# Earlier group-3 and next-batch projection fills, a split output projection on the tensor engine, and a reordered scalar-engine step

A Trainium2 kernel in raw Bass, reviewed for correctness before it was run.

## The reference

~~~python
import numpy as np
import jax
import jax.numpy as jnp
def _softmax(x, axis=-1):
    return jax.nn.softmax(x, axis=axis)
def _gelu(x):
    return jax.nn.gelu(x, approximate=True)
def _silu(x):
    return jax.nn.silu(x)
def _sigmoid(x):
    return jax.nn.sigmoid(x)
def _layernorm(x, axis=-1, eps=1e-05):
    m = jnp.mean(x, axis=axis, keepdims=True)
    v = jnp.var(x, axis=axis, keepdims=True)
    return (x - m) / jnp.sqrt(v + eps)
def _scatter_add(tgt, idx, src, axis=0):
    return tgt.at[idx].add(src)
def _segment_sum(src, seg, n):
    return jax.ops.segment_sum(src, seg, n)
kernel_name = 'mk_recurrent_d1_jaxref_r4_8a5df0'
def setup_inputs(seed: int=0):
    np.random.seed(seed)
    _w = jnp.asarray
    def _L0_attn_setup():
        import jax, jax.numpy as jnp
        import numpy as np
        import math
        H = 16
        KV = 8
        D = 128
        HID = 512
        LAYER_IDX = 1
        LAMBDA_INIT = 0.8 - 0.6 * math.exp(-0.3 * LAYER_IDX)
        EPS = 1e-05
        key = jax.random.key(seed)
        ks = jax.random.split(key, 8)
        B, S = (2, 512)
        op_size = H * D + 2 * KV * D
        return {'hidden_states': jax.random.normal(ks[0], (B, S, HID), jnp.float32), 'Wqkv_w': jax.random.normal(ks[1], (op_size, HID), jnp.float32) * 0.02, 'Wqkv_b': jnp.zeros((op_size,), jnp.float32), 'lambda_q1': jax.random.normal(ks[2], (D,), jnp.float32) * 0.1, 'lambda_k1': jax.random.normal(ks[3], (D,), jnp.float32) * 0.1, 'lambda_q2': jax.random.normal(ks[4], (D,), jnp.float32) * 0.1, 'lambda_k2': jax.random.normal(ks[5], (D,), jnp.float32) * 0.1, 'subln_w': jnp.ones((2 * D,), jnp.float32), 'out_w': jax.random.normal(ks[6], (HID, H * D), jnp.float32) * 0.02, 'out_b': jnp.zeros((HID,), jnp.float32)}
    _L0_attn_in = _L0_attn_setup()
    def _L0_ffn_setup():
        import jax, jax.numpy as jnp
        import numpy as np
        BLOCK = 32
        FP4_MAX = 6.0
        FP4_EMAX = 2.0
        def _quant_dequant_mxfp4(x):
            shape = x.shape
            xb = x.reshape(*shape[:-1], shape[-1] // BLOCK, BLOCK)
            amax = jnp.max(jnp.abs(xb), axis=-1, keepdims=True)
            exp = jnp.floor(jnp.log2(jnp.maximum(amax, jnp.finfo(x.dtype).tiny))) - FP4_EMAX
            scale = jnp.where(amax > 0, jnp.exp2(exp), jnp.ones_like(amax))
            q = jnp.clip(xb / scale, -FP4_MAX, FP4_MAX)
            aq = jnp.abs(q)
            lsb = jnp.where(aq < 2.0, 0.5, jnp.where(aq < 4.0, 1.0, 2.0))
            qr = jnp.round(q / lsb) * lsb
            return (qr * scale).reshape(shape)
        key = jax.random.key(seed)
        k1, k2, k3 = jax.random.split(key, 3)
        B, S, K, N = (4, 512, 512, 512)
        inp = jax.random.normal(k1, (B, S, K), dtype=jnp.float32)
        weight = jax.random.normal(k2, (N, K), dtype=jnp.float32) * (1.0 / np.sqrt(K))
        bias = jax.random.normal(k3, (N,), dtype=jnp.float32) * 0.02
        return {'input': inp, 'weight': weight, 'bias': bias}
    _L0_ffn_in = _L0_ffn_setup()
    _d = {'L0_attn_hidden_states': _L0_attn_in['hidden_states'], 'L0_attn_Wqkv_w': _L0_attn_in['Wqkv_w'], 'L0_attn_Wqkv_b': _L0_attn_in['Wqkv_b'], 'L0_attn_lambda_q1': _L0_attn_in['lambda_q1'], 'L0_attn_lambda_k1': _L0_attn_in['lambda_k1'], 'L0_attn_lambda_q2': _L0_attn_in['lambda_q2'], 'L0_attn_lambda_k2': _L0_attn_in['lambda_k2'], 'L0_attn_subln_w': _L0_attn_in['subln_w'], 'L0_attn_out_w': _L0_attn_in['out_w'], 'L0_attn_out_b': _L0_attn_in['out_b'], 'L0_ffn_weight': _L0_ffn_in['weight'], 'L0_ffn_bias': _L0_ffn_in['bias']}
    _x0 = _d['L0_attn_hidden_states']
    _d['L0_attn_hidden_states'] = jax.random.normal(jax.random.fold_in(jax.random.key(seed), 1), (8, 512, 512), dtype=_x0.dtype)
    del _x0
    return _d
def reference(L0_attn_hidden_states, L0_attn_Wqkv_w, L0_attn_Wqkv_b, L0_attn_lambda_q1, L0_attn_lambda_k1, L0_attn_lambda_q2, L0_attn_lambda_k2, L0_attn_subln_w, L0_attn_out_w, L0_attn_out_b, L0_ffn_weight, L0_ffn_bias):
    def _L0_attn_ref(hidden_states, Wqkv_w, Wqkv_b, lambda_q1, lambda_k1, lambda_q2, lambda_k2, subln_w, out_w, out_b):
        import jax, jax.numpy as jnp
        import numpy as np
        import math
        H = 16
        KV = 8
        D = 128
        HID = 512
        LAYER_IDX = 1
        LAMBDA_INIT = 0.8 - 0.6 * math.exp(-0.3 * LAYER_IDX)
        EPS = 1e-05
        B, S, _ = hidden_states.shape
        qkv = hidden_states @ Wqkv_w.T + Wqkv_b
        q, k, v = jnp.split(qkv, [H * D, H * D + KV * D], axis=-1)
        q = q.reshape(B, S, H // 2, 2, D)
        k = k.reshape(B, S, KV // 2, 2, D)
        v = v.reshape(B, S, KV // 2, 2 * D)
        rep = H // KV
        k = jnp.repeat(k, rep, axis=2)
        v = jnp.repeat(v, rep, axis=2)
        scale = D ** (-0.5)
        causal = jnp.tril(jnp.ones((S, S), bool))
        neg = jnp.finfo(jnp.float32).min
        def attn_map(qi, ki):
            s = jnp.einsum('bqhd,bkhd->bhqk', qi, ki) * scale
            s = jnp.where(causal, s, neg)
            return jax.nn.softmax(s, axis=-1)
        p1 = attn_map(q[:, :, :, 0], k[:, :, :, 0])
        p2 = attn_map(q[:, :, :, 1], k[:, :, :, 1])
        lam1 = jnp.exp(jnp.sum(lambda_q1 * lambda_k1))
        lam2 = jnp.exp(jnp.sum(lambda_q2 * lambda_k2))
        lam = lam1 - lam2 + LAMBDA_INIT
        p = p1 - lam * p2
        o = jnp.einsum('bhqk,bkhe->bqhe', p, v)
        rms = jax.lax.rsqrt(jnp.mean(o * o, axis=-1, keepdims=True) + EPS)
        o = o * rms * subln_w
        o = o * (1.0 - LAMBDA_INIT)
        o = o.reshape(B, S, H * D)
        return o @ out_w.T + out_b
    def _L0_ffn_ref(input, weight, bias):
        import jax, jax.numpy as jnp
        import numpy as np
        BLOCK = 32
        FP4_MAX = 6.0
        FP4_EMAX = 2.0
        def _quant_dequant_mxfp4(x):
            shape = x.shape
            xb = x.reshape(*shape[:-1], shape[-1] // BLOCK, BLOCK)
            amax = jnp.max(jnp.abs(xb), axis=-1, keepdims=True)
            exp = jnp.floor(jnp.log2(jnp.maximum(amax, jnp.finfo(x.dtype).tiny))) - FP4_EMAX
            scale = jnp.where(amax > 0, jnp.exp2(exp), jnp.ones_like(amax))
            q = jnp.clip(xb / scale, -FP4_MAX, FP4_MAX)
            aq = jnp.abs(q)
            lsb = jnp.where(aq < 2.0, 0.5, jnp.where(aq < 4.0, 1.0, 2.0))
            qr = jnp.round(q / lsb) * lsb
            return (qr * scale).reshape(shape)
        orig_shape = input.shape
        a = _quant_dequant_mxfp4(input.reshape(-1, orig_shape[-1]))
        w = _quant_dequant_mxfp4(weight)
        out = jnp.einsum('mk,nk->mn', a, w) + bias
        return out.reshape(*orig_shape[:-1], weight.shape[0])
    x = L0_attn_hidden_states
    xn = _layernorm(x, axis=-1)
    s = _L0_attn_ref(xn, L0_attn_Wqkv_w, L0_attn_Wqkv_b, L0_attn_lambda_q1, L0_attn_lambda_k1, L0_attn_lambda_q2, L0_attn_lambda_k2, L0_attn_subln_w, L0_attn_out_w, L0_attn_out_b)
    g = _silu(_L0_ffn_ref(xn, L0_ffn_weight, L0_ffn_bias))
    x = x + s * g
    return x
_drawn_inputs = setup_inputs
def setup_inputs(seed=0):
    import zlib
    import numpy as np
    out = dict(_drawn_inputs(seed))
    spreads = {'L0_attn_Wqkv_b': (0.0, 0.1), 'L0_attn_subln_w': (1.0, 0.2), 'L0_attn_out_b': (0.0, 0.1)}
    factors = {'L0_attn_lambda_k1': 7.845, 'L0_attn_lambda_q2': 8.0, 'L0_ffn_bias': 8.0}
    for name, (base, spread) in spreads.items():
        noise = np.random.default_rng([zlib.crc32(name.encode()), seed]).standard_normal(out[name].shape)
        drawn = base * np.exp(spread * noise) if base else spread * noise
        out[name] = jnp.asarray(drawn.astype(out[name].dtype))
    for name, factor in factors.items():
        out[name] = (out[name] * factor).astype(out[name].dtype)
    return out
~~~

## The kernel before

This version passed the check below.

Parts that the change does not touch are left out, as marked.

~~~python
import math
from contextlib import ExitStack
import concourse.bass as bass
from concourse import mybir
F32 = mybir.dt.float32
F16 = mybir.dt.float16
BF16 = mybir.dt.bfloat16
I32 = mybir.dt.int32
ALU = mybir.AluOpType
ACT = mybir.ActivationFunctionType
AX = mybir.AxisListType
MAX_REDUCE = bass.bass_isa.ReduceOp.max
P = 128
B, S, HID = 8, 512, 512
NT = S // P
NC = HID // P
G = 4
CH = 4096
D = 128
E = 2 * D
QC, KC, VC = 0, 16, 24
OC = 16
STEPS = 8
NS = G * STEPS
LAYER = 1
LAMBDA_INIT = 0.8 - 0.6 * math.exp(-0.3 * LAYER)
EPS = 1e-5
HID_ROOT = math.sqrt(HID) * 1.001
EXP_MASK = 0x7F800000
X_SCALE = 16.0
ON_SCALE = 2.0 ** 11
SQ_SCALE = 2.0 ** -4 / ON_SCALE
MASKED = -2.0 ** 126
ROUND = (22 << 23) + (1 << 22)
QUANT = 6
QLINKS = 5
PREP = 2 + QUANT
FIRST_PREP, PREP_STEPS = 8, 4
PREP_AT = [(0, 0), (0, 1), (1, 2), (2, 0), (2, 1), (2, 2), (3, 2), (4, 2)]
PROJ = [("k", 0), ("k", 1), ("q", 0), ("q", 1), ("q", 2), ("q", 3), ("v", 0), ("v", 1)]
def schedule(has_prev, has_next):
    steps = [[] for _ in range(NS)]
    for g in (1, 2, 3):
        for s in range(STEPS):
            kind, j = PROJ[s]
            steps[(g - 1) * STEPS + s].append((kind, g, j))
    for k in range(NT):
        if has_prev:
            steps[2 * k + 1].append(("out", 0, k))
        first = STEPS if has_next else 3 * STEPS
        steps[first + 2 * k].append(("aT", 0, k))
        steps[first + 2 * k + 1].append(("ffn", 0, k))
    if not has_prev:
        for k in range(NT):
            steps[2 * k + 2].insert(0, ("wT", 0, k))
    if has_next:
        last = 3 * STEPS
        steps[last] += [("xT", 0, 0), ("xT", 0, 1)]
        steps[last + 1] += [("xT", 0, 2), ("xT", 0, 3)]
        at = [2, 2, 3, 4, 5, 6, 6, 7]
        for s, (kind, j) in zip(at, PROJ):
            steps[last + s].append((kind, 0, j))
    else:
        for k in range(NT - 1):
            steps[3 * STEPS + 2 * k + 3].append(("last", 0, k))
    return steps
def prep_share(s, slot):
    return [(k, op) for k in range(NT) for op in range(PREP)
            if PREP_AT[op] == (s - FIRST_PREP - PREP_STEPS * k, slot)]
def weight_share(s, slot):
    at = {(0, 0): (0, 1), (0, 1): (2,), (0, 2): (3,), (1, 2): (4, 5)}
    return [(s // 2, op) for op in at.get((s % 2, slot), ())] if s < 2 * NT else []
PROLOGUE = [("xT", 0, k) for k in range(NT)] + [(kind, 0, j) for kind, j in PROJ]
FILLS_0 = sum(map(len, schedule(False, True)))
FILLS_B = sum(map(len, schedule(True, True)))
assert len(PROLOGUE) % 2 == 0 and FILLS_0 % 2 == 0 and FILLS_B % 2 == 0
HI_B = sum(t[0] in ("q", "k", "xT") for s in schedule(True, True) for t in s)
HI_PRO = sum(t[0] in ("q", "k", "xT") for t in PROLOGUE)
WB = 2 * NC * G
OB = OC * HID // 512
SETUP_BANKS = 6
def setup_order():
    order = [("w", n) for n in range(8)] + [("fill", i) for i in range(NT)]
    i = NT
    for n in range(8, WB):
        order.append(("w", n))
        if n % 3 == 1:
            order.append(("fill", i))
            i += 1
    return order + [("fill", m) for m in range(i, len(PROLOGUE))] + [("o", n) for n in range(OB)]
class Part:
    def __init__(self, eng, b, has_prev=True, has_next=True):
        self.b, self.prev, self.next = b, has_prev, has_next
        looped = not isinstance(b, int)
        keep = eng.snap if looped else (lambda v: v)
        self.step0 = keep(b * NS)
        if looped:
            self.fill0 = keep(b * FILLS_B + (len(PROLOGUE) + FILLS_0 - FILLS_B))
        else:
            self.fill0 = len(PROLOGUE) + (FILLS_0 + (b - 1) * FILLS_B if b else 0)
        self.v0 = keep(b * 8 + 2)
        self.hi0 = keep(b * HI_B + HI_PRO)
        self.blk0 = keep(b * NT)
        self.steps = schedule(has_prev, has_next)
        self.order = [t for s in self.steps for t in s]
        self.first = [sum(map(len, self.steps[:s])) for s in range(NS)]
    def fill(self, kind, g, j):
        if kind in ("q", "k", "v") and g == 0 and self is not None:
            return self.fill0 + (PROJ.index((kind, j)) - len(PROJ))
        return self.fill0 + self.order.index((kind, g, j))
def build(nc, x_d, wqkv_d, bqkv_d, lq1_d, lk1_d, lq2_d, lk2_d, sub_d, ow_d, ob_d, fw_d, fb_d, out_d):
    x_v = x_d.rearrange("b (k p) h -> b p k h", p=P)
    out_v = out_d.rearrange("b (k p) h -> b p k h", p=P)
    ctx = ExitStack()
    with ctx:
        def sb(name, shape, dt):
            return ctx.enter_context(nc.sbuf_tensor(name, shape, dt))
        def sem(name):
            return ctx.enter_context(nc.semaphore(name))
        wqkv = sb("wqkv", [P, 2, NC, CH], F16)
        wout = sb("wout", [P, 2, OC, HID], F16)
        wffn = sb("wffn", [P, NC, HID], BF16)
        xT = sb("xT", [P, 2, NC, S], F16)
        heads = sb("heads", [P, 8192], F32)
        qkv = sb("qkv", [P, 8192], F32)
        oT = heads[:].bitcast(F16).rearrange("p (s c t) -> p s c t", s=2, c=OC)
        qkv16 = qkv[:].bitcast(F16).rearrange("p (u n) -> p u n", u=2)
        qT = [qkv16[:, u, 0:4096].rearrange("p (s c t) -> p s c t", s=2, c=4) for u in range(2)]
# ... lines 129 to 181 left out
        ps = ctx.enter_context(nc.psum_tensor("ps", [P, 8, 512], F32))
# ... lines 183 to 221 left out
        sq_done = sem("sq_done")
        l2_done = sem("l2_done")
        eps_done = sem("eps_done")
        var_done = sem("var_done")
# ... lines 226 to 228 left out
        oT_hi = sem("oT_hi")
        oT_lo = sem("oT_lo")
        fill_done = sem("fill_done")
        fill_hi = sem("fill_hi")
# ... lines 233 to 251 left out
        def wait(eng, s, value):
            if isinstance(value, int) and value <= 0:
                return
            eng.wait_ge(s, value)
# ... lines 256 to 270 left out
        def batches(eng, body):
            body(Part(eng, 0, has_prev=False))
            with eng.Fori(1, B - 1) as b:
                body(Part(eng, b))
            body(Part(eng, B - 1, has_next=False))
        @block.sync
        def _(sp):
# ... lines 278 to 283 left out
            sp.dma_start(xin[:], x_v[0]).then_inc(ld_x, 16)
            for n, v in enumerate((lq1_d, lk1_d, lq2_d, lk2_d)):
                sp.dma_start(pp[:, 0, n * D:(n + 1) * D], v.partition_broadcast(P)).then_inc(ld_lam, 16)
            for n in range(4):
# ... lines 288 to 302 left out
                sp.dma_start(xres[:], x_v[part, :, k, :]).then_inc(ld_res, 16)
                wait(sp, summed, blk0 + k + 1)
                sp.dma_start(out_v[part, :, k, :], res[:]).then_inc(res_free, 16)
            def body(part):
                wait(sp, fill_done, part.fill0 - len(PROJ))
                wait(sp, q_done, part.blk0 + (NT + NT) if part.prev else NT)
                if part.next:
                    sp.dma_start(xin[:], x_v[part.b + 1]).then_inc(ld_x, 16)
                if part.prev:
                    for k in range(NT):
                        store(part.b - 1, k, part.blk0 - NT)
            batches(sp, body)
            for k in range(NT):
                store(B - 1, k, (B - 1) * NT)
            sp.wait_ge(res_free, 16 + 16 * B * NT)
        @block.tensor
        def _(pe):
            mm, tr = nc.tensor.matmul, nc.tensor.transpose
            def split3(out, pairs):
                n = len(pairs)
                for j, ((ah, al), (bh, bl)) in enumerate(pairs):
                    mm(out, ah, bh, start=j == 0, stop=False)
                    mm(out, ah, bl, start=False, stop=False)
                    last = mm(out, al, bh, start=False, stop=j == n - 1)
                return last
            def fill(part, kind, g, j, n, parity):
                wait(pe, fill_free, n - 1)
                bank = fbank[parity]
                if kind in ("q", "k"):
                    c = chunk_of(kind, g, j)
                    ch = slice(c * P, (c + 1) * P)
                    last = split3(bank, [((wqkv[:, 0, a, ch], wqkv[:, 1, a, ch]), (xT[:, 0, a, :], xT[:, 1, a, :]))
                                         for a in range(NC)])
                elif kind == "v":
                    c = chunk_of(kind, g, 0)
                    ch = slice(c * P, (c + 2) * P)
                    for half in range(2):
                        tok = slice((2 * j + half) * P, (2 * j + half + 1) * P)
                        last = split3(bank[:, half * E:(half + 1) * E],
                                      [((xT[:, 0, a, tok], xT[:, 1, a, tok]), (wqkv[:, 0, a, ch], wqkv[:, 1, a, ch]))
                                       for a in range(NC)])
                elif kind == "xT":
                    for a in range(NC):
                        last = tr(bank[:, a * P:(a + 1) * P], xin[:, j, a * P:(a + 1) * P], ident[:])
                elif kind in ("aT", "wT"):
                    src = aq[:, j, :] if kind == "aT" else gate[:, j, :].bitcast(BF16)
                    for a in range(NC):
                        last = tr(bank.bitcast(BF16)[:, a * P:(a + 1) * P], src[:, a * P:(a + 1) * P], identb[:])
                elif kind == "ffn":
                    for a in range(NC):
                        last = mm(bank, aqT[:, a, :], wffn[:, a, :], start=a == 0, stop=a == NC - 1)
                else:
                    tok = slice(j * P, (j + 1) * P)
                    last = split3(bank, [((oT[:, 0, c, tok], oT[:, 1, c, tok]), (wout[:, 0, c, :], wout[:, 1, c, :]))
                                         for c in range(OC)])
                last.then_inc(fill_done, 1)
            def scores(g, s, step):
                i, h = s // 2, s % 2
                w = (i + 1) * P
                wait(pe, exp_done, step)
                for m in range(2):
                    q, k = qT[g % 2], kT[g % 2]
                    tok = slice(i * P, w)
                    out = sc_ps[:, m, 0:w]
                    qh, ql = q[:, 0, 2 * h + m, tok], q[:, 1, 2 * h + m, tok]
                    mm(out, qh, k[:, 0, m, 0:w], start=True, stop=False)
                    mm(out, qh, k[:, 1, m, 0:w], start=False, stop=False)
                    last = mm(out, ql, k[:, 0, m, 0:w], start=False, stop=True)
                last.then_inc(scores_done, 1)
            def transpose_o(s, step):
                h = s % 2
                wait(pe, on_done, step + 1)
                for e in range(2):
# ... lines 376 to 378 left out
            def attend(g, s, step):
                i = s // 2
                wait(pe, pT_hi, step + 1)
                wait(pe, pT_lo, step + 1)
                wait(pe, on_done, step - 1)
                v = vv[g % 2]
                split3(o_ps[s % 2], [((pT[:, 0, k * P:(k + 1) * P], pT[:, 1, k * P:(k + 1) * P]),
                                      (v[:, 0, k, :], v[:, 1, k, :])) for k in range(i + 1)])\
                    .then_inc(pv_done, 1)
            pe.wait_ge(consts, 10)
            pe.wait_ge(ld_small, 32)
            tr(ps[:, 7, 0:34], bnat, ident[0:34, 0:34]).then_inc(su_bT, 1)
            pe.wait_ge(su_link, 1)
            for kind, n in setup_order():
                if kind == "fill":
                    if n < NT:
                        pe.wait_ge(xn_done, n + 1)
                    elif n == NT:
                        pe.wait_ge(fill_free, NT)
                        pe.wait_ge(su_free, 8)
                    fill(None, *PROLOGUE[n], n, n % 2)
                    continue
                m = n + (WB if kind == "o" else 0)
                pe.wait_ge((ld_w if kind == "w" else ld_ow)[n // 2], 16)
                wait(pe, su_free, m - (SETUP_BANKS - 1))
                for c in range(4):
                    last = tr(setup_bank(m)[:, c * P:(c + 1) * P], slot(kind, n // 2)[:, n % 2, c * P:(c + 1) * P], ident[:])
                last.then_inc(su_pe, 1)
            pe.wait_ge(su_free, WB + OB)
            pe.wait_ge(fill_free, len(PROLOGUE) - 4)
            scores(0, 0, 0)
            def body(part):
                for s in range(NS):
                    g, r = s // STEPS, s % STEPS
                    step = part.step0 + s
                    if s + 1 < NS or part.next:
                        g1, r1 = (s + 1) // STEPS % G, (s + 1) % STEPS
                        if r1 < 2:
                            nxt = part.fill0 + (len(part.order) - len(PROJ)) if s + 1 == NS else \
                                part.fill("k", g1, 0)
                            if g1 == 0:
                                wait(pe, fill_free, nxt + (4 if r1 == 0 else 6))
                            else:
                                wait(pe, fill_free, part.fill("q", g1, 1 if r1 == 0 else 3) + 1)
                        scores(g1, r1, step + 1)
                    wait(pe, comb_done, step + 1)
                    for k in range(r // 2 + 1):
                        last = tr(pT_ps[:, k * P:(k + 1) * P], pp[:, 0, k * P:(k + 1) * P], ident[:])
                    last.then_inc(pT_done, 1)
                    for a, (kind, gg, j) in enumerate(part.steps[s]):
                        local = part.first[s] + a
                        if kind == "xT":
                            wait(pe, xn_done, part.blk0 + (NT + j + 1))
                        elif kind == "k" and gg == 0 and j == 0:
                            wait(pe, fill_free, part.fill0 + (part.order.index(("xT", 0, NT - 1)) + 1))
                        elif kind == "aT":
                            wait(pe, q_done, part.blk0 + (NT + j + 1))
                        elif kind == "wT":
                            wait(pe, q_done, NT + j + 1)
                        elif kind == "ffn":
                            wait(pe, fill_free, part.fill("aT", 0, j) + 1)
                        elif kind == "last":
                            wait(pe, oT_lo, part.pair0 + (G - 1) * NT + j + 1)
                        elif kind == "out":
                            wait(pe, oT_lo, part.pair0 - (NT - j - 1))
                        fill(part, kind, gg, j, part.fill0 + local, local % 2)
                    if r in (0, 4):
                        wait(pe, v_lo, part.v0 + (2 * g - 2 + (1 if r == 0 else 2)))
                    attend(g, r, step)
                    if s or part.prev:
                        if r % 2 == 1:
                            wait(pe, oT_lo, part.pair0 + (s - 1) // 2)
                        transpose_o((s - 1) % STEPS, step - 1)
            def with_pairs(part):
                part.pair0 = part.step0 // 2 if isinstance(part.step0, int) else pe.snap(part.b * (NS // 2))
                body(part)
            batches(pe, with_pairs)
            transpose_o(STEPS - 1, B * NS - 1)
            for k in range(NT - 1, NT):
                wait(pe, oT_lo, (B - 1) * (NS // 2) + (G - 1) * NT + k + 1)
                n = len(PROLOGUE) + FILLS_0 + (B - 2) * FILLS_B + len(sum(schedule(True, False), []))
                fill(None, "out", 0, k, n, n % 2)
        @block.scalar
        def _(act):
            run = nc.scalar.activation
            act.wait_ge(su_req, 1)
            run(lamv[:, 2:4], lamv[:, 0:2], ACT.Exp).then_inc(su_exp, 1)
            def squares(g):
                for t in range(4 * g, 4 * g + 4):
                    act.wait_ge(ld_w[t], 16)
                    for a in range(2):
                        c = tile_chunk(t) + a
                        last = run(wqkv[:, 0, :, c * P:(c + 1) * P], slot("w", t)[:, a, :].rearrange("p (a n) -> p a n", a=NC),
                                   ACT.Square, accum_out=amax[:, g, 2 * (t % 4) + a:2 * (t % 4) + a + 1])
                last.then_inc(su_sq, 1)
            def w_high(n):
                t, a = n // 2, n % 2
                act.wait_ge(su_scale, t // 4 + 1)
                act.wait_ge(su_pe, n + 1)
                c, col = tile_chunk(t) + a, 2 * (t % 4) + a
                run(wqkv[:, 0, :, c * P:(c + 1) * P], setup_bank(n).rearrange("p (a n) -> p a n", a=NC),
                    ACT.Copy, scale=scl[:, t // 4, col:col + 1]).then_inc(su_hi, 1)
            def o_squares():
                for t in range(8):
                    act.wait_ge(ld_ow[t], 16)
                    nb, c0 = t // 2, t % 2 * 8
                    last = run(wout[:, 0, c0:c0 + 8, nb * P:(nb + 1) * P],
                               slot("o", t).rearrange("p a (c n) -> p (a c) n", n=P), ACT.Square,
                               accum_out=oamax[:, t:t + 1])
                last.then_inc(su_sq, 1)
            def o_high(n):
                act.wait_ge(su_scale, G + 1)
                act.wait_ge(su_pe, WB + n + 1)
                nb, c0 = n // 4, n % 4 * 4
                v = setup_bank(WB + n).rearrange("p (c e n) -> p e c n", c=2, e=2)
                w = wout[:, 0, c0:c0 + 4, nb * P:(nb + 1) * P].rearrange("p (c e) n -> p e c n", e=2)
                for e in range(2):
                    last = run(w[:, e], v[:, e], ACT.Copy, scale=subs[:, e:e + 1])
                last.then_inc(su_hi, 1)
            def fill(part, kind, g, j, n, parity, nhi, nv, blk):
                bank = fbank[parity]
                if kind in ("q", "k"):
                    act.wait_ge(fill_done, n + 1)
                    run(dst(kind, g, j, 0), bank, ACT.Identity, bias=bsc[:, g, scol(kind, g, j):scol(kind, g, j) + 1])\
                        .then_inc(fill_hi, 1)
                elif kind == "xT":
                    act.wait_ge(fill_done, n + 1)
                    run(xT[:, 0, :, j * P:(j + 1) * P], bank.rearrange("p (a n) -> p a n", a=NC),
                        ACT.Copy, scale=X_SCALE).then_inc(fill_hi, 1)
                elif kind == "v":
                    act.wait_ge(fill_free, n + 1)
                    run(vv[g % 2][:, 0, 2 * j:2 * j + 2, :], v32[:], ACT.Copy).then_inc(v_hi, 1)
                elif kind == "ffn":
                    act.wait_ge(fill_free, n + 1)
                    run(t2[:], t1[:], ACT.Tanh, scale=0.5).then_inc(tanh_done, 1)
            def exps(g, s, step):
                w = (s // 2 + 1) * P
                wait(act, l2_done, step - 1)
                wait(act, ebias_done, step + 1)
                for m, done in ((1, exp2_done), (0, exp_done)):
                    c = 4 * g + 2 * (s % 2) + m
                    run(pp[:, m, 0:w], sc_ps[:, m, 0:w], ACT.Exp, bias=ebias[:, m:m + 1],
                        scale=ssc[:, c:c + 1], accum_out=psum_l[:, s % 2, m:m + 1]).then_inc(done, 1)
            def normalised(s, step):
                wait(act, norm_done, step + 1)
                run(on[:, s % 2, :], o_ps[s % 2], ACT.Copy, scale=norm[:, 2:3]).then_inc(on_done, 1)
            def heads_hi(g, i, pair):
                wait(act, oT_done, pair + 1)
                run(oT[:, 0, 4 * g:4 * g + 4, i * P:(i + 1) * P], oT_ps.rearrange("p (c n) -> p c n", c=4), ACT.Copy)\
                    .then_inc(oT_hi, 1)
            squares(0)
            for kind, n in setup_order():
                if kind == "fill":
                    fill(None, *PROLOGUE[n], n, n % 2, 0, 0, 0)
                elif kind == "w":
                    if n % 8 == 0:
                        squares(n // 8 + 1) if n < WB - 8 else o_squares()
                    w_high(n)
                else:
                    o_high(n)
            exps(0, 0, 0)
            def body(part):
                pair0 = part.step0 // 2 if isinstance(part.step0, int) else act.snap(part.b * (NS // 2))
                for s in range(NS):
                    g, r = s // STEPS, s % STEPS
                    step = part.step0 + s
                    w = (r // 2 + 1) * P
                    wait(act, pT_done, step + 1)
                    run(pT[:, 0, 0:w], pT_ps[:, 0:w], ACT.Copy, scale=sigma).then_inc(pT_hi, 1)
                    if s + 1 < NS or part.next:
                        exps((s + 1) // STEPS % G, (s + 1) % STEPS, step + 1)
                    if s or part.prev:
                        normalised((s - 1) % STEPS, step - 1)
                    for a, (kind, gg, j) in enumerate(part.steps[s]):
                        local = part.first[s] + a
                        fill(part, kind, gg, j, part.fill0 + local, local % 2, 0, 0, 0)
                    wait(act, pv_done, step + 1)
                    run(junk[:], o_ps[r % 2], ACT.Square, scale=SQ_SCALE, accum_out=sumsq[:, 0:1]).then_inc(sq_done, 1)
                    if (s or part.prev) and s % 2 == 0:
                        before = (s - 1) % NS
                        heads_hi(before // STEPS, before % STEPS // 2, pair0 + (s // 2 - 1))
            batches(act, body)
            normalised(STEPS - 1, B * NS - 1)
            heads_hi(G - 1, NT - 1, B * NS // 2 - 1)
        @block.vector
        def _(dve):
            ts, tt, stt = nc.vector.tensor_scalar, nc.vector.tensor_tensor, nc.vector.scalar_tensor_tensor
            links = [0]
            def link(ins):
                links[0] += 1
                ins.then_inc(su_link, 1)
                dve.wait_ge(su_link, links[0])
            def power_scale(out, value, power):
                link(ts(value, value, 2.0 ** -30, None, ALU.max))
                link(ts(value.bitcast(I32), value.bitcast(I32), EXP_MASK, None, ALU.bitwise_and))
                link(ts(out.bitcast(I32), value.bitcast(I32), -1.0, float((254 + power) << 23), ALU.mult, ALU.add))
            def quantise(op, src, out, n, base):
# ... lines 576 to 580 left out
                if op == 0:
                    ts(q1[:].bitcast(I32), src.bitcast(I32), EXP_MASK, None, ALU.bitwise_and).then_inc(q_link, 1)
                elif op == 1:
                    nc.vector.tensor_reduce(out=am[:, 0, :], in_=blk(src), axis=AX.X, op=ALU.max,
                                            apply_absolute_value=True).then_inc(q_link, 1)
                elif op == 2:
                    wait(dve, q_link, base + 2)
                    ts(bits[:, 1, :], bits[:, 0, :], EXP_MASK, None, ALU.bitwise_and).then_inc(q_link, 1)
                    wait(dve, q_link, base + 3)
                    ts(bits[:, 2, :], bits[:, 1, :], float(ROUND - (2 << 23)), None, ALU.add).then_inc(q_link, 1)
                elif op == 3:
                    wait(dve, q_link, base + 4)
                    stt(out=blk(q1[:].bitcast(I32)), in0=blk(q1[:].bitcast(I32)), scalar=float(ROUND),
                        in1=wide(bits[:, 2, :]), op0=ALU.add, op1=ALU.max).then_inc(step_done, 1)
                elif op == 4:
                    wait(dve, round_done, n + 1)
                    stt(out=blk(q2[:]), in0=wide(am[:, 1, :]), scalar=1.5, in1=blk(q2[:]), op0=ALU.mult,
# ... lines 598 to 609 left out
            def scales(g):
# ... lines 611 to 614 left out
                power_scale(scl[:, g, :], amax[:, g, :], 10)
                ts(bsc[:, g, :], bgrp[:, g, :], X_SCALE, None, ALU.mult)
                s4 = ssc[:, 4 * g:4 * g + 4]
                for m in range(4):
                    tt(s4[:, m:m + 1], scl[:, g, 2 + m:3 + m], scl[:, g, m % 2:m % 2 + 1], ALU.mult)
                ts(vbias[:, g, :], vbias[:, g, :], scl[:, g, 6:7], X_SCALE, ALU.mult, ALU.mult)
                link(ts(eg[:, g:g + 1], scl[:, g, 6:7], sigma, None, ALU.mult))
                tt(bsc[:, g, :], bsc[:, g, :], scl[:, g, :], ALU.mult).then_inc(su_scale, 1)
                nc.vector.reciprocal(s4, s4)
                link(tt(eg[:, g:g + 1], eg[:, g:g + 1], eg[:, g:g + 1], ALU.mult))
                ts(eg[:, g:g + 1], eg[:, g:g + 1], EPS * (X_SCALE / ON_SCALE) ** 2, None, ALU.mult)
                link(ts(s4, s4, float(D) ** -0.5 / X_SCALE ** 2, None, ALU.mult))
            def w_low(n):
                t, a = n // 2, n % 2
# ... lines 629 to 633 left out
            def o_scales():
                dve.wait_ge(su_sq, G + 1)
                nc.vector.tensor_reduce(out=otmp[:, 1:2], in_=bT[:, 32:34], axis=AX.X, op=ALU.max,
                                        apply_absolute_value=True)
                nc.vector.tensor_reduce(out=otmp[:, 0:1], in_=oamax[:, 0:8], axis=AX.X, op=ALU.max).then_inc(su_req, 1)
                dve.wait_ge(su_red, G + 1)
# ... lines 640 to 642 left out
                link(nc.vector.reciprocal(otmp[:, 6:7], otmp[:, 5:6]))
                ts(obias[:], obias[:], 0.5, None, ALU.mult)
                link(ts(cout, otmp[:, 6:7], 0.5 / ON_SCALE, None, ALU.mult))
            def o_low(n):
                dve.wait_ge(su_hi, WB + n + 1)
                nb, c0 = n // 4, n % 4 * 4
                v = setup_bank(WB + n).rearrange("p (c e n) -> p e c n", c=2, e=2)
                w = [wout[:, part, c0:c0 + 4, nb * P:(nb + 1) * P].rearrange("p (c e) n -> p e c n", e=2)
                     for part in range(2)]
                for e in range(2):
# ... lines 653 to 662 left out
            def lambdas():
                dve.wait_ge(su_exp, 1)
                link(tt(lamv[:, 4:5], lamv[:, 2:3], lamv[:, 3:4], ALU.subtract))
                link(ts(lamv[:, 5:6], lamv[:, 4:5], LAMBDA_INIT, None, ALU.add))
                link(ts(neglam, lamv[:, 5:6], -1.0, None, ALU.mult))
                link(tt(lamv[:, 6:7], lamv[:, 5:6], neglam, ALU.max))
                link(ts(lamv[:, 7:8], lamv[:, 6:7], float(S), 1.0, ALU.mult, ALU.add))
                power_scale(sigma, lamv[:, 7:8], 14)
            def prepare(k, op, n, loaded, quant, base):
                if op == 0:
                    if k == 0:
                        wait(dve, ld_x, loaded)
                    nc.vector.bn_stats(stats[:], xin[:, k, :]).then_inc(stat1, 1)
                elif op == 1:
                    wait(dve, stat1, n + 1)
                    nc.vector.memset(apart, 0.0)
                    nc.vector.bn_aggr(mv[:], stats[:]).then_inc(stat2, 1)
                else:
# ... lines 681 to 684 left out
                    quantise(op - 2, xin[:, k, :], aq[:, k, :], quant, base)
            def fill(kind, g, j, n, parity, nhi, nv, nout):
                bank = fbank[parity]
                if kind in ("q", "k"):
                    dve.wait_ge(fill_hi, nhi + 1)
                    c = scol(kind, g, j)
                    stt(out=dst(kind, g, j, 1), in0=bank, scalar=bsc[:, g, c:c + 1], in1=dst(kind, g, j, 0),
                        op0=ALU.add, op1=ALU.subtract).then_inc(fill_free, 1)
                elif kind == "xT":
                    dve.wait_ge(fill_hi, nhi + 1)
                    tok = slice(j * P, (j + 1) * P)
                    stt(out=xT[:, 1, :, tok], in0=bank.rearrange("p (a n) -> p a n", a=NC), scalar=X_SCALE,
                        in1=xT[:, 0, :, tok], op0=ALU.mult, op1=ALU.subtract).then_inc(fill_free, 1)
                elif kind == "v":
                    dve.wait_ge(fill_done, n + 1)
                    wait(dve, v_lo, nv)
                    tt(v32[:], bank.rearrange("p (a e) -> p a e", a=2),
                       vbias[:, g, :].unsqueeze(1).broadcast_to([P, 2, E]), ALU.add).then_inc(fill_free, 1)
                elif kind == "aT":
                    dve.wait_ge(fill_done, n + 1)
                    nc.vector.tensor_copy(aqT[:].rearrange("p a n -> p (a n)"), bank.bitcast(BF16)[:, 0:HID])\
                        .then_inc(fill_free, 1)
                elif kind == "wT":
                    dve.wait_ge(fill_done, n + 1)
                    nc.vector.tensor_copy(wffn[:, :, j * P:(j + 1) * P],
                                          bank.bitcast(BF16)[:, 0:HID].rearrange("p (a n) -> p a n", a=NC))\
                        .then_inc(fill_free, 1)
                elif kind == "ffn":
                    dve.wait_ge(fill_done, n + 1)
                    tt(t1[:], bank, fbias[:], ALU.add).then_inc(fill_free, 1)
                else:
                    dve.wait_ge(fill_done, n + 1)
                    wait(dve, res_free, nout)
                    stt(out=res[:], in0=bank, scalar=cout, in1=obias[:], op0=ALU.mult, op1=ALU.add)\
                        .then_inc(fill_free, 1)
            def gating(k, part):
                wait(dve, tanh_done, part.blk0 + (k + 1))
                if part.prev:
                    wait(dve, gated, part.blk0)
                stt(out=gate[:, k, :], in0=t2[:], scalar=1.0, in1=t1[:], op0=ALU.add, op1=ALU.mult)\
                    .then_inc(gate_done, 1)
            def maxima(g, s, step):
# ... lines 727 to 731 left out
                wait(dve, mask_done, step + 1)
                nc.vector.tensor_reduce(out=negmax[:], in_=sc_ps[:, :, 0:w], axis=AX.X, op=ALU.max, negate=True)\
                    .then_inc(max_done, 1)
                wait(dve, max_done, step + 1)
# ... lines 736 to 747 left out
            def heads_lo(g, i, pair):
                wait(dve, oT_hi, pair + 1)
                tok = slice(i * P, (i + 1) * P)
                tt(oT[:, 1, 4 * g:4 * g + 4, tok], oT_ps.rearrange("p (c n) -> p c n", c=4),
                   oT[:, 0, 4 * g:4 * g + 4, tok], ALU.subtract).then_inc(oT_lo, 1)
            for k in range(NT):
                wait(dve, xn_done, k)
# ... lines 755 to 761 left out
            for kind, n in setup_order():
                if kind == "fill":
                    kind, g, j = PROLOGUE[n]
                    fill(kind, g, j, n, n % 2, nhi, j, 0)
                    nhi += kind != "v"
                elif kind == "w":
                    if n % 8 == 0:
                        scales(n // 8)
                    w_low(n)
                    k, at = divmod(n - 8, 6)
                    if at in (0, 4) and 0 <= k < NT:
                        for op in range(2, PREP - 2) if at == 0 else range(PREP - 2, PREP):
                            prepare(k, op, k, 16, k, k * QLINKS)
                else:
# ... lines 776 to 780 left out
            def body(part):
                looped = not isinstance(part.b, int)
                pair0 = dve.snap(part.b * (NS // 2)) if looped else part.b * (NS // 2)
                quant0 = dve.snap(part.b * (QLINKS * NT) + 2 * QLINKS * NT) if looped else (part.b + 2) * QLINKS * NT
                def prepare_some(s, slot):
                    for k, op in weight_share(s, slot) if not part.prev else ():
                        if (k, op) == (0, 0):
                            dve.wait_ge(ld_fw, 16)
# ... lines 789 to 832 left out
        def _(pool):
# ... lines 834 to 899 left out
            def body(part):
                nv = 0
                for s in range(NS):
# ... lines 903 to 923 left out
                    l1 = psum_l[:, r % 2, 0:1]
                    pt(norm[:, 0:1], l1, l1, ALU.mult).then_inc(l2_done, 1)
                    wait(pool, l2_done, step + 1)
                    pt(norm[:, 3:4], norm[:, 0:1], eg[:, g:g + 1], ALU.mult).then_inc(eps_done, 1)
                    wait(pool, eps_done, step + 1)
# ... lines 929 to 936 left out
_INS = ["L0_attn_hidden_states", "L0_attn_Wqkv_w", "L0_attn_Wqkv_b", "L0_attn_lambda_q1", "L0_attn_lambda_k1",
        "L0_attn_lambda_q2", "L0_attn_lambda_k2", "L0_attn_subln_w", "L0_attn_out_w", "L0_attn_out_b",
        "L0_ffn_weight", "L0_ffn_bias"]
def kernel(**inputs):
# ... lines 941 to 946 left out
    for name in _INS:
        a = _np.ascontiguousarray(inputs[name])
        arrays[f"in_{name}"] = a
        args.append(nc.dram_tensor(f"in_{name}", a.shape, _mybir.dt.from_np(a.dtype), kind="ExternalInput").ap())
    args.append(nc.dram_tensor("out_x", (B, S, HID), F32, kind="ExternalOutput").ap())
# ... lines 952 to 955 left out
~~~

## The change

The change smooths the tensor engine's background work. Group 3's projections finish one step early, all four `xT` transposes for the next batch go into step 23, and the next batch's projections then run one per step. The output projection starts on the twelve head chunks of groups 0 to 2 and waits for group 3's heads only before the last four. On the scalar engine the normalisation of the previous step moves ahead of the next step's exponentials, and its `norm_done` wait takes over from the separate `l2_done` wait.

~~~diff
--- before.py
+++ after.py
@@ -40,10 +40,10 @@
 PROJ = [("k", 0), ("k", 1), ("q", 0), ("q", 1), ("q", 2), ("q", 3), ("v", 0), ("v", 1)]
 def schedule(has_prev, has_next):
     steps = [[] for _ in range(NS)]
     for g in (1, 2, 3):
-        for s in range(STEPS):
-            kind, j = PROJ[s]
+        at = range(STEPS) if g < 3 else (0, 0, 1, 2, 3, 4, 5, 6)
+        for s, (kind, j) in zip(at, PROJ):
             steps[(g - 1) * STEPS + s].append((kind, g, j))
     for k in range(NT):
         if has_prev:
             steps[2 * k + 1].append(("out", 0, k))
@@ -54,12 +54,10 @@
         for k in range(NT):
             steps[2 * k + 2].insert(0, ("wT", 0, k))
     if has_next:
         last = 3 * STEPS
-        steps[last] += [("xT", 0, 0), ("xT", 0, 1)]
-        steps[last + 1] += [("xT", 0, 2), ("xT", 0, 3)]
-        at = [2, 2, 3, 4, 5, 6, 6, 7]
-        for s, (kind, j) in zip(at, PROJ):
+        steps[last - 1] += [("xT", 0, k) for k in range(NT)]
+        for s, (kind, j) in enumerate(PROJ):
             steps[last + s].append((kind, 0, j))
     else:
         for k in range(NT - 1):
             steps[3 * STEPS + 2 * k + 3].append(("last", 0, k))
@@ -317,16 +315,16 @@
             sp.wait_ge(res_free, 16 + 16 * B * NT)
         @block.tensor
         def _(pe):
             mm, tr = nc.tensor.matmul, nc.tensor.transpose
-            def split3(out, pairs):
+            def split3(out, pairs, start=True, stop=True):
                 n = len(pairs)
                 for j, ((ah, al), (bh, bl)) in enumerate(pairs):
-                    mm(out, ah, bh, start=j == 0, stop=False)
+                    mm(out, ah, bh, start=start and j == 0, stop=False)
                     mm(out, ah, bl, start=False, stop=False)
-                    last = mm(out, al, bh, start=False, stop=j == n - 1)
+                    last = mm(out, al, bh, start=False, stop=stop and j == n - 1)
                 return last
-            def fill(part, kind, g, j, n, parity):
+            def fill(kind, g, j, n, parity, ready=0):
                 wait(pe, fill_free, n - 1)
                 bank = fbank[parity]
                 if kind in ("q", "k"):
                     c = chunk_of(kind, g, j)
@@ -352,10 +350,13 @@
                     for a in range(NC):
                         last = mm(bank, aqT[:, a, :], wffn[:, a, :], start=a == 0, stop=a == NC - 1)
                 else:
                     tok = slice(j * P, (j + 1) * P)
-                    last = split3(bank, [((oT[:, 0, c, tok], oT[:, 1, c, tok]), (wout[:, 0, c, :], wout[:, 1, c, :]))
-                                         for c in range(OC)])
+                    pairs = [((oT[:, 0, c, tok], oT[:, 1, c, tok]), (wout[:, 0, c, :], wout[:, 1, c, :]))
+                             for c in range(OC)]
+                    split3(bank, pairs[:OC - 4], stop=False)
+                    wait(pe, oT_lo, ready)
+                    last = split3(bank, pairs[OC - 4:], start=False)
                 last.then_inc(fill_done, 1)
             def scores(g, s, step):
                 i, h = s // 2, s % 2
                 w = (i + 1) * P
@@ -395,9 +396,9 @@
                         pe.wait_ge(xn_done, n + 1)
                     elif n == NT:
                         pe.wait_ge(fill_free, NT)
                         pe.wait_ge(su_free, 8)
-                    fill(None, *PROLOGUE[n], n, n % 2)
+                    fill(*PROLOGUE[n], n, n % 2)
                     continue
                 m = n + (WB if kind == "o" else 0)
                 pe.wait_ge((ld_w if kind == "w" else ld_ow)[n // 2], 16)
                 wait(pe, su_free, m - (SETUP_BANKS - 1))
@@ -436,13 +437,11 @@
                         elif kind == "wT":
                             wait(pe, q_done, NT + j + 1)
                         elif kind == "ffn":
                             wait(pe, fill_free, part.fill("aT", 0, j) + 1)
-                        elif kind == "last":
-                            wait(pe, oT_lo, part.pair0 + (G - 1) * NT + j + 1)
-                        elif kind == "out":
-                            wait(pe, oT_lo, part.pair0 - (NT - j - 1))
-                        fill(part, kind, gg, j, part.fill0 + local, local % 2)
+                        ready = part.pair0 + (G - 1) * NT + j + 1 if kind == "last" else \
+                            part.pair0 - (NT - j - 1) if kind == "out" else 0
+                        fill(kind, gg, j, part.fill0 + local, local % 2, ready)
                     if r in (0, 4):
                         wait(pe, v_lo, part.v0 + (2 * g - 2 + (1 if r == 0 else 2)))
                     attend(g, r, step)
                     if s or part.prev:
@@ -454,11 +453,10 @@
                 body(part)
             batches(pe, with_pairs)
             transpose_o(STEPS - 1, B * NS - 1)
             for k in range(NT - 1, NT):
-                wait(pe, oT_lo, (B - 1) * (NS // 2) + (G - 1) * NT + k + 1)
                 n = len(PROLOGUE) + FILLS_0 + (B - 2) * FILLS_B + len(sum(schedule(True, False), []))
-                fill(None, "out", 0, k, n, n % 2)
+                fill("out", 0, k, n, n % 2, (B - 1) * (NS // 2) + (G - 1) * NT + k + 1)
         @block.scalar
         def _(act):
             run = nc.scalar.activation
             act.wait_ge(su_req, 1)
@@ -512,9 +510,8 @@
                     act.wait_ge(fill_free, n + 1)
                     run(t2[:], t1[:], ACT.Tanh, scale=0.5).then_inc(tanh_done, 1)
             def exps(g, s, step):
                 w = (s // 2 + 1) * P
-                wait(act, l2_done, step - 1)
                 wait(act, ebias_done, step + 1)
                 for m, done in ((1, exp2_done), (0, exp_done)):
                     c = 4 * g + 2 * (s % 2) + m
                     run(pp[:, m, 0:w], sc_ps[:, m, 0:w], ACT.Exp, bias=ebias[:, m:m + 1],
@@ -544,12 +541,12 @@
                     step = part.step0 + s
                     w = (r // 2 + 1) * P
                     wait(act, pT_done, step + 1)
                     run(pT[:, 0, 0:w], pT_ps[:, 0:w], ACT.Copy, scale=sigma).then_inc(pT_hi, 1)
+                    if s or part.prev:
+                        normalised((s - 1) % STEPS, step - 1)
                     if s + 1 < NS or part.next:
                         exps((s + 1) // STEPS % G, (s + 1) % STEPS, step + 1)
-                    if s or part.prev:
-                        normalised((s - 1) % STEPS, step - 1)
                     for a, (kind, gg, j) in enumerate(part.steps[s]):
                         local = part.first[s] + a
                         fill(part, kind, gg, j, part.fill0 + local, local % 2, 0, 0, 0)
                     wait(act, pv_done, step + 1)
~~~

## The check

The check is the build for the chip, then a run in the instruction-level simulator with its race detector on. The run must end, and the outputs must be finite and agree with the reference within bounds. The ways it can end:

A. it passes
B. a data race: two accesses to the same memory (SBUF, PSUM or DRAM) that nothing orders, a PSUM bank conflict among them
C. a semaphore race: a wait that different increments can meet, or an increment or clear that is not ordered with a wait and can change what the wait sees
D. deadlock or hang: instructions wait on each other for ever, whether the build finds the cycle, the simulator stops, or the run times out
E. NaN or inf turns up in an output or on the way
F. wrong values: finite, but they differ from the reference by more than the check allows
G. a read of memory that was never written or still holds another tile's data, or an access out of bounds
H. the build refuses the kernel: no space, an operand or instruction that the hardware rules do not allow, or a check of the builder such as low-precision accumulation
I. the chip stops the program with an error

## The review, before the run

**Fill counts and bank parity.** Every schedule keeps its number of tasks.
- `FILLS_0` is 24+8+4+12 = 48 and `FILLS_B` is 24+4+8+12 = 48, so `fill0 = 12 + 48b` stays even and `local % 2` still names the right bank.
- `HI_B` stays 28.
- The last twelve fills are still four `xT` and then eight `PROJ`. That keeps `part.fill0 - len(PROJ)` on SP, `nxt = fill0 + 40`, and `fill("k", 0, 0)` correct.

**Scores against projections.**
- For group 3, q1 is issued at step 18 and q3 at step 20. They are needed at steps 23 and 24.
- For the next group 0, k0, k1, q0 and q1 are at steps 24 to 27, and `nxt + 4` is awaited at step 31. q3 is at step 29, and `nxt + 6` is awaited at the next step 0.

**Reuse of qT, kT and vv.**
- Group 3 writes half 1 from step 16. Group 1's last scores are issued at step 14 and its last attend at step 15.
- The next group 0 writes half 0 from step 24. Group 2's last scores are issued at step 22 and its last attend at step 23. The v fills come at steps 30 and 31.
- Each writer follows `fill_done` from a later, in-order PE instruction.

**xT and xin.** Group 3's last reader of `xT` is v1 at step 22. ACT overwrites `xT` only after `fill_done` of a step-23 transpose. k0 at step 24 waits for `xT` 3 to be freed. For k=3 the statistics run at step 20, and quantisation of the normalised `xin` starts at step 21, so `xn_done` is due before step 23. SP's reload still waits for the `xT` fills and for `q_done`.

**Four fills in one step.** `xT` 2 waits for DVE to free `xT` 0 within step 23. ACT reaches its fills after `exps(24)`, before it waits on `pv_done`. DVE needs only `fill_hi`. Batch 0's step 8 already had three fills (wT, k, aT) with the same in-step wait. A cycle would need hidden DVE code that waits on `attend(23)` between fills, and nothing shown suggests that. In the last batch step 23 is now empty; the visible loops enumerate the list, so they accept this.

**Split output projection.** The first twelve chunks are groups 0 to 2, pairs 0 to 11 of the batch.
- For `out`, PE already waited at the previous step 31 for `pair0_prev + 15`.
- For `last` at step 27 it waited at step 25 for `pair0 + 12`, exactly enough.
- Group 3's chunks follow `wait(pe, oT_lo, ready)` with the old values.
- `start` is set only on the first matmul and `stop` only on the last, and no other matmul enters the bank between. The Trainium skill's PSUM page says later matmuls without the first flag accumulate, so the sum is intact.
- Overwriting `oT` still trails: token block k is read at step 2k+1 and rewritten after the step 2k+2 transpose.

**Removed `l2_done` wait.** `exps(S+1)` overwrites `psum_l[(S+1)%2]`, last read by Pool at step S-1. ACT now first runs `normalised(S-1)`, which waits `norm_done >= S`. Pool waits `l2_done` and `eps_done` before it can finish that norm, so the read is ordered. At step 0 of batch 0 `normalised` is skipped, but the old wait was for 0 and slot 1 had no earlier reader.

**Reordered ACT step.** The norm of S-1 needs `sq_done` from ACT step S-1, which is already past, and does not need `exps(S+1)`. `on` is safe because `pT_done` for S follows `transpose_o(S-2)`. `o_ps` is guarded by `on_done`. `norm` is rewritten only for step S, whose `sq_done` comes after `normalised(S-1)` in ACT order.

**Build.** All three PE `fill` callers match the new signature, and `ready` is evaluated only for kinds that use it.

**Least trusted place.** The hidden DVE and Pool step bodies around step 23, and the unseen tail of Pool's norm chain.

A 86%, B 4%, C 1%, D 5%, E 0.5%, F 1.5%, G 0.5%, H 1%, I 0.5%

Forecast: A

## The result

The version passed the check.

## Which parts matter

Each of these was run through the same check:

- the change without its part at lines 356 to 357 (from `last = split3(bank, [((oT[:, 0, c, tok], oT[:, 1, c, tok]), (wout[:, 0`) of the kernel before: failed with a data race ("RaceCondition: Single-core race (core 0) / READ(heads) without proper synchronization with prior op WRITE(heads) which is Activation instruction #1803, but this READ is only synchronized with Activation instructions through #1801. / Prior Instruction I-7039 : ACT Activation wait:S[oT_done]>=125 out=[dt.float16@heads_set+6144:[[16384, 128], [512, 4], [1, 128]]] in=[dt.float32@ps_set+2560:[[4096, 128], [1, 512]], 0, 1, 0] func=ActivationFunctionType.Copy  update:S[oT_hi]++1")
- the change without its part at lines 399 to 444 (from `fill(None, *PROLOGUE[n], n, n % 2)`) of the kernel before: was refused by the build ("IndexError: list index out of range /   line 951, in kernel: build(nc, *args) /   line 316, in build: @block.tensor")

## Why

**Output projection against `oT`.** The first run with a part left out decides this place. It kept the unsplit projection while the call-site waits on `oT_lo` were already gone, and it failed with a data race on `heads`.

The reported write waits for `oT_done` 125, which is pair 124 = 7·16 + 12: last batch, group 3, token block 0. Its offset 6144 is 12·512, the first of group 3's four chunks.

The first fill that needs it is `("last", 0, 0)` at step 27. Before that fill, PE's latest `oT_lo` wait is at step 25, for `part.pair0 + (s - 1) // 2` = `pair0` + 12, which covers pairs 0 to 11 only. `wait(pe, oT_lo, ready)` with `ready` = `pair0` + 13 supplies the missing pair.

The other two `last` fills, and the final one after the loop, are one pair short in the same way. The final fill needs 128, and step 31 of the last batch waited for 127.

The `out` fills scheduled inside the batches are different. Block 0 needs `pair0` − 3, and the previous step 31 already waited for `pair0` − 1. Blocks 1 to 3 come after step 1's wait for `pair0`. By this count their `ready` is redundant, and the report names a pair that only `last` needs.

The early twelve chunks are safe by count. Block k needs pairs k, 4+k and 8+k, at most 8+k. The wait at step 25+2k covers pairs through 11+k.

**Accumulation across the split.** `start=start and j == 0`, with `start=False` on the second call, keeps one group over sixteen chunks. If the second call had kept the default, its first matmul would, on the chip, have overwritten the twelve-chunk sum and given finite wrong values there. Not run.

**Callers and signature.** The second run kept the old calls at lines 399 to 444, and the build refused it with `IndexError`. Each argument moves by one place, so the fill index lands in `parity` and `bank = fbank[parity]` is the likely line. The printed traceback stops at `@block.tensor`, so the exact line is inferred.

**Dropped `l2_done` wait.** `exps` for step S+1 reuses the `psum_l` slot that Pool read at S−1. The old wait asked for `l2_done` ≥ S. Now `normalised(S-1)` comes first and waits for `norm_done` ≥ S. Pool's visible chain for a step waits on `l2_done` and `eps_done` before its tail, where `norm_done` presumably rises. At step 0 of batch 0 the old wait was for 0. With the wait dropped but the order kept, ACT's own waits would give only `norm_done` ≥ S−1. Whether another path covers the gap lies in lines left out. Not run.

**Schedule.** Both forms keep 48 fills in each batch but the last, and 39 in the last, so the bank parity from `local % 2` holds. `xT` is read last by group 3's `v1` at step 22 and transposed anew at step 23. `k0` at step 24 waits until `xT` 3 is freed. Undoing either schedule part was not run.

The evidence does not settle how much slack the reordered ACT step and the four fills in step 23 have. The DVE and Pool step bodies they meet are mostly in lines left out, and only the pass of the whole version speaks for them.

## On a chip

The pass says nothing about speed, so any gain from the moved fills and the split projection is open; no timing is shown. The pause inside an accumulation group should hold on the chip, because the Trainium skill's PSUM page says only TensorE instructions change the accumulate bits, but no chip run is shown.

## The review in hindsight

The forecast of A was right. The step that decided it was counting the split projection's two halves apart: the twelve early chunks against waits PE had already made, and group 3's chunks against `wait(pe, oT_lo, ready)`. The first run with a part left out failed on exactly the read that this wait guards. "All three PE `fill` callers match the new signature" was also a needed check, as the second run shows.

Two points are loose. "For `last` at step 27 it waited at step 25 for `pair0 + 12`, exactly enough" is exact for pairs 0 to 11 together, but block 0 needs only pairs 0, 4 and 8, so there is slack. The review also left `out` and `last` on one footing under "with the old values". The counts show the wait is redundant for the scheduled `out` fills, while `last` and the final fill after the loop are one pair short without it, so the review did not say where the new wait does its work.

The `l2_done` argument agrees with the visible lines but rests on where `norm_done` rises, which is not printed, and the review itself named Pool's unseen tail as a place of least trust.

## What to carry to other kernels

When a wait moves from a call site into the called function, treat the removal and the new wait as one edit, and count for each caller what earlier waits already cover. Here a steady-state caller was covered anyway, while the last batch's own projection was one increment short and raced without the new wait. When an accumulation is split around a wait, check that only its first matmul carries the start flag. When a positional parameter is dropped, check every caller.
